# A change to a kernel

A Trainium2 kernel in raw Bass. Each change is traced through the code before it is run; then its result is given, and at the end why.

## The inputs

From the reference program:

~~~python
kernel_name = 'mk_seq_postln_d4_jaxref_r8_ce08e7'
~~~

The reference program's inputs, by name, type and shape:

~~~text
L0_attn_x: float32 [4, 1024, 128]
L0_attn_W_in: float32 [128, 128]
L0_attn_W_router: float32 [4, 128]
L0_attn_W_kv: float32 [256, 128]
L0_attn_W_beta: float32 [128, 128]
L0_attn_b_beta: float32 [4, 32]
L0_attn_W_q: float32 [32, 128]
L0_attn_W_out: float32 [128, 32]
L0_ffn_cn_w1: float32 [128, 128]
L0_ffn_cn_b1: float32 [128]
L0_ffn_cn_w2: float32 [128, 64]
L0_ffn_cn_b2: float32 [64]
L0_ffn_cn_w3: float32 [64, 32]
L0_ffn_cn_b3: float32 [32]
L0_ffn_cn_w4: float32 [32, 1]
L0_ffn_cn_b4: float32 [1]
L0_ffn_gc_w1: float32 [128, 64]
L0_ffn_gc_b1: float32 [64]
L0_ffn_gc_w2: float32 [64, 32]
L0_ffn_gc_b2: float32 [32]
L0_ffn_gc_w3: float32 [32, 1]
L0_ffn_gc_b3: float32 [1]
L0_ffn_adaptive_range: float32 [1]
L1_attn_pre_norm_w: float32 [128]
L1_attn_conv_w: float32 [128, 1, 4]
L1_attn_conv_b: float32 [128]
L1_attn_w_a: float32 [128, 128]
L1_attn_w_i: float32 [128, 128]
L1_attn_w_v: float32 [128, 128]
L1_attn_out_proj_w: float32 [128, 128]
L1_attn_decay_bias: float32 [128]
L1_attn_ffn_norm_w: float32 [128]
L1_attn_w_gate_up: float32 [1024, 128]
L1_attn_w_down: float32 [128, 512]
L1_ffn_weights: float32 [128, 128]
L1_ffn_scale: float32 [128]
L1_ffn_bias: float32 [128]
L2_attn_W_in: float32 [128, 136]
L2_attn_b_in: float32 [136]
L2_attn_W_g: float32 [136, 8]
L2_attn_b_g: float32 [8]
L2_attn_W_out: float32 [136, 128]
L2_attn_b_out: float32 [128]
L2_ffn_w_gate: float32 [352, 128]
L2_ffn_w_up: float32 [352, 128]
L2_ffn_w_down: float32 [128, 352]
L3_attn_ln1_w: float32 [2, 128]
L3_attn_ln2_w: float32 [2, 128]
L3_attn_x_maa: float32 [2, 128]
L3_attn_w_maa: float32 [2, 128]
L3_attn_k_maa: float32 [2, 128]
L3_attn_v_maa: float32 [2, 128]
L3_attn_r_maa: float32 [2, 128]
L3_attn_g_maa: float32 [2, 128]
L3_attn_tm_w1: float32 [2, 128, 160]
L3_attn_tm_w2: float32 [2, 5, 32, 128]
L3_attn_td_w1: float32 [2, 128, 64]
L3_attn_td_w2: float32 [2, 64, 128]
L3_attn_time_decay: float32 [2, 2, 64]
L3_attn_time_first: float32 [2, 2, 64]
L3_attn_Wr: float32 [2, 128, 128]
L3_attn_Wk: float32 [2, 128, 128]
L3_attn_Wv: float32 [2, 128, 128]
L3_attn_Wo: float32 [2, 128, 128]
L3_attn_Wg: float32 [2, 128, 128]
L3_attn_gn_w: float32 [2, 128]
L3_attn_gn_b: float32 [2, 128]
L3_attn_ck_maa: float32 [2, 128]
L3_attn_cr_maa: float32 [2, 128]
L3_attn_cWk: float32 [2, 128, 384]
L3_attn_cWv: float32 [2, 384, 128]
L3_attn_cWr: float32 [2, 128, 128]
L3_attn_ln_out_w: float32 [128]
L3_ffn_Wqkv: float32 [6, 128, 3072]
L3_ffn_q_scale: float32 [6, 64]
L3_ffn_k_scale: float32 [6, 64]
L3_ffn_Wo: float32 [6, 1024, 128]
L3_ffn_ln_g: float32 [6, 128]
L3_ffn_ln_b: float32 [6, 128]
L3_ffn_W1: float32 [6, 128, 682]
L3_ffn_b1: float32 [6, 682]
L3_ffn_W2: float32 [6, 341, 128]
L3_ffn_b2: float32 [6, 128]
~~~

## The kernel

This version passes the check below. Parts that the changes do not touch are left out, as marked.

~~~python
from contextlib import ExitStack
import numpy as np
import concourse.bass as bass
import concourse.mybir as mybir
F32 = mybir.dt.float32
U32 = mybir.dt.uint32
ALU = mybir.AluOpType
ACT = mybir.ActivationFunctionType
AX = mybir.AxisListType.X
P = 128
BATCH, SEQ = 4, 1024
TOK = BATCH * SEQ
# ... lines 13 to 22 left out
class Engine:
    def __init__(self, name, eng, sems, known, found):
        self.name, self.eng, self.sems, self.known, self.found = name, eng, sems, known, found
        self.layer, self.n, self.loops = None, 0, {}
    def enter(self, layer, bias=0):
        self.layer, self.n = layer, bias
# ... lines 29 to 41 left out
    def loaded(self, label=None):
        self.n += 15
        return self.did(label)[0], 16
    def last(self):
        return self._value(self.layer, self.name, tuple(self.loops), self.n, 0, None)
    def after(self, *label, back=0, of=None, layer=None):
        key = (layer or self.layer, *label)
        if self.known is None:
            return self.sems[layer or self.layer, self.name], 1
        return self._value(*self.known.at[key], back, of)
    def _value(self, layer, name, loops, n, back, of):
# ... lines 53 to 55 left out
        if back:
            of = of or loops[-1]
            n -= back * self.known.per[layer, name, of][0]
# ... lines 59 to 67 left out
    def turns(self, loop, count, also=()):
# ... lines 69 to 94 left out
STEPS = 32
# ... lines 96 to 102 left out
LAYERS = ["cells", "coupling", "recurrence", "binary", "scan", "fp4", "rwkv", "entry", "local", "exit"]
# ... lines 104 to 182 left out
class Core:
    def __init__(self, nc, ctx, ins, out, places, known, found, layers):
# ... lines 185 to 187 left out
        self.sems.update({(a, e): ctx.enter_context(nc.semaphore(f"{a}_{e}_landed"))
                          for a in ("entry", "local", "exit") for e in STREAMS})
# ... lines 190 to 198 left out
        self.dram = ins
# ... lines 200 to 213 left out
    def w(self, layer, name, a=0, n=None):
# ... lines 215 to 217 left out
    def fill(self, e, ring, implied=False):
# ... lines 219 to 224 left out
        elif ring.per_turn is not None:
            e.eng.wait_ge(*e.after("drained", ring.name, ring.phase, k - n + ring.per_turn, back=1))
# ... lines 227 to 238 left out
    def norm_pe(self, e, tag, src, sq, ready, centre=True, mean="mean"):
        if centre:
            for t in range(TILES):
                e.eng.wait_ge(*e.after(*ready, t))
                self.product(e, self.to_dve, [(self.c(mean), src[:, tok(t)])])
# ... lines 244 to 246 left out
    def norm_act(self, e, tag, src, sq, ready, eps, centre=True):
        for t in range(TILES):
# ... lines 249 to 252 left out
            self.nc.scalar.activation(sq[:, tok(t)], src[:, tok(t)], ACT.Square).then_inc(*e.did((tag, "squares", t)))
# ... lines 254 to 262 left out
    def norm_dve(self, e, tag, src, sq, dst, ready, scale=None, centre=True):
        if centre:
            for t in range(TILES):
                e.eng.wait_ge(*e.after(*ready, t))
                bank, label = self.drain(e, self.to_dve)
                self.nc.vector.tensor_tensor(src[:, tok(t)], src[:, tok(t)], bank, ALU.subtract).then_inc(
                    *e.did(label))
                e.found.at[(e.layer, tag, "centred", t)] = e.found.at[(e.layer, *label)]
        for t in range(TILES):
            e.eng.wait_ge(*e.after(tag, "rstd", t))
            if scale is None:
                self.nc.vector.tensor_tensor(dst[:, tok(t)], src[:, tok(t)], sq[:, tok(t)], ALU.mult).then_inc(
                    *e.did((tag, "x", t)))
            else:
                self.nc.vector.scalar_tensor_tensor(dst[:, tok(t)], src[:, tok(t)], scale, sq[:, tok(t)],
# ... lines 278 to 280 left out
    def begin(self, e, layer, bias=0):
        before = "setup" if layer == self.layers[0] else self.layers[self.layers.index(layer) - 1]
# ... lines 283 to 294 left out
    st = core.b[7]
# ... lines 296 to 308 left out
def cells_tensor(core, e):
# ... lines 310 to 357 left out
    with e.turns("time", SEQ // STEPS):
        for s in range(STEPS):
            at = lambda x, h: x[:, h * HALF:(h + 1) * HALF]
            pe.wait_ge(*(e.after("kS", s - 1) if s else e.after("kS", STEPS - 1, back=1)))
# ... lines 362 to 364 left out
            for h in range(PARTS):
                pe.wait_ge(*(e.after("kT", s - 1, h) if s else e.after("kT", STEPS - 1, h, back=1)))
# ... lines 367 to 369 left out
            if s > 0:
                pe.wait_ge(*e.after("S", s - 1, PARTS - 1))
                if s == 1:
                    pe.wait_ge(*e.after("qd_c"))
                    pe.wait_ge(*e.after("out", back=1))
                nc.tensor.matmul(out_bank[:, (s - 1) * 4:s * 4], u["S"][s % 2], u["qd_c"][:, (s - 1) * 4:s * 4],
                                 start=True, stop=True, skip_group_check=True).then_inc(*e.did(("Sq", s - 1)))
            if s + 1 < STEPS:
                if s >= 1:
                    pe.wait_ge(*e.after("outer", s - 1, PARTS - 1))
                else:
                    pe.wait_ge(*e.after("outer", STEPS - 1, PARTS - 1, back=1))
                if (s + 1) % 4 == 0:
                    pe.wait_ge(*e.after("xrep", (s + 1) // 4, back=1))
                values(s + 1, ("v", s + 1))
            g, m = (s // 4 - 1) % G, s % 4
            if m == 0:
                pe.wait_ge(*e.after("xrep", g, back=int(s < 4)))
                pe.wait_ge(*e.after("beta", (g - 2) % G, back=int(s < 8)))
# ... lines 389 to 411 left out
def cells_scalar(core, e):
# ... lines 413 to 430 left out
    def repeat_x(g, start, label, turn=None):
        src = u["xp"][:, start:start + TOK].rearrange("p (b t) -> p t b", b=BATCH)
        src = src[:, 0:4, :] if turn is None else src[:, bass.ds(turn * STEPS, 4), :]
        nc.scalar.activation(u["xrep"][:, 4 * g:4 * g + 4, :].rearrange("p s (b j) -> p s b j", b=BATCH),
                             src.unsqueeze(3).broadcast_to([P, 4, BATCH, 32]), ACT.Copy).then_inc(*e.did(label))
# ... lines 436 to 442 left out
    with e.turns("time", SEQ // STEPS) as turn:
        for s in range(STEPS):
# ... lines 445 to 453 left out
            if s % 4 == 0:
                g = (s // 4 - 2) % G
                act.wait_ge(*e.after("bS", 4 * g + 3, back=int(s < 8)))
                act.wait_ge(*e.after("logits", g, back=int(s < 4)))
# ... lines 458 to 467 left out
def cells_vector(core, e):
# ... lines 469 to 494 left out
    for h in range(2):
        bank, label = core.drain(e, core.to_dve)
        qd = u["qd"][:, 0:TOK].rearrange("p (t b) -> p t b", b=BATCH)[:, h * TILE:(h + 1) * TILE, :]
        tt(qd, bank.unsqueeze(2).broadcast_to([P, TILE, BATCH]),
           core.c("own_seq").unsqueeze(1).broadcast_to([P, TILE, BATCH]), ALU.mult).then_inc(*e.did(label))
# ... lines 500 to 522 left out
    tt(lg, lg, row[0].unsqueeze(1).broadcast_to([P, BLK, SEQ]), ALU.subtract).then_inc(*e.did("lmax"))
# ... lines 524 to 539 left out
    tt(wt, wt, row[0].unsqueeze(1).broadcast_to([P, BLK, SEQ]), ALU.mult).then_inc(*e.did())
# ... lines 541 to 548 left out
    tt(wt, wt, row[1].unsqueeze(1).broadcast_to([P, BLK, SEQ]), ALU.mult).then_inc(*e.did())
# ... lines 550 to 557 left out
    def spread(v, s, h):
        return v[:, NB * h:NB * h + NB, s].unsqueeze(2).broadcast_to([P, NB, NST])
    cut = lambda a, h: a[:, h * HALF:(h + 1) * HALF].rearrange("p (n i) -> p n i", n=NB)
    with e.turns("time", SEQ // STEPS) as turn:
# ... lines 562 to 565 left out
        dve.wait_ge(*e.after("aS", STEPS - 1, back=1))
# ... lines 567 to 571 left out
        dve.wait_ge(*e.after("Sq", STEPS - 1, back=1))
        nc.vector.tensor_scalar(u["qd_c"], u["qd"][:, bass.ds(turn * (STEPS * BATCH), STEPS * BATCH)], 1.0, None,
                                ALU.mult).then_inc(*e.did("qd_c"))
        for s in range(STEPS):
# ... lines 576 to 588 left out
            for h in range(PARTS):
# ... lines 590 to 592 left out
                elif s == 0:
                    dve.wait_ge(*e.after("Sq", STEPS - 2, back=1))
# ... lines 595 to 630 left out
def cells_pool(core, e):
# ... lines 632 to 636 left out
    with e.turns("time", SEQ // STEPS) as turn:
        for s in range(STEPS):
            S = u["S"][s % 2]
            for h in range(PARTS):
                pool.wait_ge(*(e.after("S", s - 1, h) if s else e.after("S", STEPS - 1, h, back=1)))
            if s % 4 == 0:
                pool.wait_ge(*e.after("beta", s // 4, back=int(s // 4 < G - 2)))
            nc.gpsimd.tensor_tensor(u["bS"], S, u["beta"][:, s, :], ALU.mult).then_inc(*e.did(("bS", s)))
            by = lambda v: v[:, :, s].unsqueeze(2).broadcast_to([P, BLK, NST])
# ... lines 646 to 699 left out
def coupling_vector(core, e):
# ... lines 701 to 714 left out
    for c in range(CYCLES):
        src = b[5] if c else core.x
        for t in range(TILES):
# ... lines 718 to 724 left out
            nc.vector.tensor_tensor(b[5][:, tok(t)], b[4][:, tok(t)], src[:, tok(t)], ALU.add).then_inc(
# ... lines 726 to 793 left out
def recurrence_vector(core, e):
# ... lines 795 to 843 left out
    for s in range(BATCH):
# ... lines 845 to 864 left out
        tt(chunks(b[0], s), chunks(b[0], s), sm[:, 64:64 + n].unsqueeze(2).broadcast_to([P, n, CHUNK]),
# ... lines 866 to 978 left out
def round_fp4(core, e, tag, mag, sign, out, other, n, weights_of_sign=True):
# ... lines 980 to 983 left out
    scale, inverse = sm[:, 0:k], sm[:, 1024:1024 + k]
    blocks = lambda a: a.rearrange("p (k i) -> p k i", i=QBLK)
    spread = lambda a: a.unsqueeze(2).broadcast_to([P, k, QBLK])
# ... lines 987 to 991 left out
    nc.vector.reciprocal(inverse, scale).then_inc(*e.did())
    chain()
    tt(blocks(mag), blocks(mag), spread(inverse), ALU.mult).then_inc(*e.did())
# ... lines 995 to 1159 left out
RL, HS, WC = 2, 64, 16
# ... lines 1161 to 1179 left out
def rwkv_tensor(core, e):
# ... lines 1181 to 1184 left out
    for r in range(RL):
# ... lines 1186 to 1202 left out
        for d in range(WC):
            for t in range(TILES):
                pe.wait_ge(*e.after(f"{r}pair", d, t))
                n = (TILE // WC) * (WC - d)
                src = b[7][:, tok(t)] if d == 0 else b[7][:, tok(t)].rearrange("p (c s) -> p c s", s=WC)[:, :, d:WC]
                core.product(e, core.to_dve, [(core.c("block64"), src)], cols=n)
# ... lines 1209 to 1250 left out
def rwkv_scalar(core, e):
# ... lines 1252 to 1256 left out
    for r in range(RL):
# ... lines 1258 to 1295 left out
        for s in range(BATCH):
            for j in range(8):
# ... lines 1298 to 1301 left out
                nc.scalar.activation(m, bank[:, P:2 * P].unsqueeze(1).broadcast_to([P, PER_TILE, P]),
# ... lines 1303 to 1306 left out
                for half in range(2):
                    bank, label = core.drain(e, core.to_act)
                    src = bank.rearrange("p (c v) -> p c v", v=P)
                    dst = b[6 + s % 2][:, (j * 8 + half * 4) * HS:(j * 8 + half * 4 + 4) * HS].rearrange(
                        "p (c v) -> p c v", v=HS)
                    nc.scalar.activation(dst[0:64], src[0:64, :, 0:64], ACT.Copy).then_inc(*e.did())
                    nc.scalar.activation(dst[64:P], src[64:P, :, 64:P], ACT.Copy).then_inc(*e.did(label))
# ... lines 1314 to 1327 left out
def rwkv_vector(core, e):
# ... lines 1329 to 1345 left out
    for r in range(RL):
# ... lines 1347 to 1411 left out
        for s in range(BATCH):
            cs = C[:, seq(s)].rearrange("p (c s) -> p c s", s=WC)
            tt(T[:, seq(s)].rearrange("p (c s) -> p c s", s=WC), cs,
               cs[:, :, WC - 1:WC].broadcast_to([P, CH_SEQ, WC]), ALU.subtract).then_inc(*e.did((f"{r}toend", s)))
            alias((f"{r}pair_done", s), (f"{r}toend", s))
        nc.vector.tensor_copy(core.small2[:, 0:RCH].unsqueeze(2), ends).then_inc(*e.did(f"{r}ends"))
# ... lines 1418 to 1423 left out
        def masked(s, j):
            m = sm[:, (j % 2) * 1024:(j % 2 + 1) * 1024].rearrange("p (c v) -> p c v", c=PER_TILE)
            dve.wait_ge(*e.after(f"{r}vcopy", s, j))
            tt(m, m, core.c("own_chunk").unsqueeze(2).broadcast_to([P, PER_TILE, P]), ALU.mult).then_inc(
# ... lines 1428 to 1505 left out
DEPTH, HEADS, HEAD, WIN = 6, 16, 64, 32
GROUPS = HEADS // 4
SUBS = TILE // P
HALVES = SEQ // TILE
QUARTERS, QTOK = 4, SEQ // 4
# ... lines 1511 to 1515 left out
STREAMS = ("moved", "xs", "xs2", "wk", "wq", "vo", "ffn", "keys_out", "keys_in", "queries_out", "queries_in",
# ... lines 1517 to 1535 left out
def local_layout(i):
    out = {"qk": [], "vo": [], "ffn": [], "scale": []}
    n = HEADS * HEAD
    for d in range(DEPTH):
        g = lambda k: i["L3_ffn_" + k][d]
        qkv = g("Wqkv")
        units = lambda a: a.reshape(P, GROUPS, 4, 2, 32).transpose(0, 1, 3, 2, 4).reshape(P, -1)
# ... lines 1543 to 1556 left out
class Work:
# ... lines 1558 to 1562 left out
    def fill(self, e, *name):
# ... lines 1564 to 1566 left out
        if e.known is not None:
# ... lines 1568 to 1570 left out
            elif e.loops:
                again = max(m for m in range(len(order)) if m % n == k % n)
                e.eng.wait_ge(*e.after("freed", *order[again], back=1))
        return self.banks[k % n]
def local_buffers(core):
    b = core.b
    cut = lambda a, at, n: a[:, at:at + n]
    units = lambda a, n: a.rearrange("p (g u t) -> p g u t", u=2, t=n)
    even = core.wbuf[0]
    return dict(
        Z=b[8], Q=[units(cut(b[1], n * 2048, 2048), QTOK) for n in range(2)],
        K=[units(cut(a, 0, 2304), WIN + QTOK) for a in (b[2], b[0])],
        norms=cut(b[3], 0, 2048).rearrange("p (n g t) -> p n g t", n=2, t=QTOK),
        vo=cut(b[3], 2048, 2048).rearrange("p (r c) -> p r c", r=4),
        table=[cut(b[4], n * SEQ, SEQ) for n in range(4)],
        prob=[cut(b[5], n * 1024, 1024).rearrange("p (c k) -> p c k", c=HEADS) for n in range(2)],
        probT=[cut(b[5], (2 + n) * 1024, 1024).rearrange("p (c w q) -> p c w q", c=HEADS, w=2) for n in range(2)],
        slots=[cut(b[6], n * TILE, TILE) for n in range(8)] + [cut(b[7], n * TILE, TILE) for n in range(4)],
        wk=cut(b[7], 2048, 1024), wq=cut(b[7], 3072, 1024),
        m=[cut(a, 2304, 1024) for a in (b[2], b[0])] + [cut(core.small, n * 1024, 1024) for n in range(2)],
        sq=[cut(a, 3328, TILE) for a in (b[2], b[0])] + [cut(even, 3584 + n * TILE, TILE) for n in range(2)],
        xs=cut(core.x, 0, SEQ), xs2=cut(core.x, SEQ, SEQ),
        fsq=[cut(core.x, 2 * SEQ + n * TILE, TILE) for n in range(2)],
        normed=[cut(core.x, 3 * SEQ + n * TILE, TILE) for n in range(2)],
        gelu=[cut(even, n * TILE, TILE) for n in range(3)], gated=[cut(even, 1536 + n * TILE, TILE) for n in range(3)],
        inverse=[cut(even, 3072 + n * QTOK, QTOK) for n in range(2)], attention=cut(b[2], 3840, QTOK),
        top=[cut(core.heads, 32 * n, 16) for n in range(2)], total=[cut(core.heads, 32 * n + 16, 16) for n in range(2)],
        scales=cut(core.heads, 64, 42), scale=cut(core.heads, 106, 6),
        pairs=[cut(b[6], n * 2048, 2048) for n in range(2)], folded=[cut(b[1], 2048, 2048), cut(b[5], 0, 2048)],
        score_banks=core.bank[3:5], value_banks=core.bank[5:7], out_bank=core.bank[7],
    )
NAMES = ("K", "Q")
def earlier(f):
    return (f - 1, {}) if f else (QUARTERS - 1, {"back": 1})
def ffn_w(core, name, a=0, n=None):
    at, m, rows = core.w_at["ffn"][name]
    return core.wbuf[1][0:rows, at + a:at + (m if n is None else a + n)]
def shifted_load(sp, dst, Z, start, n, first):
    skip = 1 if first else 0
    top = sp.dma_start(dst[0:64, :], Z[0:64, bass.ds(start, n)])
    low = sp.dma_start(dst[64:P, skip:n], Z[64:P, bass.ds(start - 1 + skip, n - skip)])
    return top, low
def entry_sync(core, e):
    sp, u, d_ = e.eng, local_buffers(core), core.dram
    for sem, n in e.everything(core.layers[core.layers.index("entry") - 1] if core.layers[0] != "entry" else "setup"):
        sp.wait_ge(sem, n)
    e.enter("entry")
    st = core.streams(e)
    for s in st.values():
        s.enter("entry")
    sp.dma_start(u["Z"][:, :], core.x[:, :]).then_inc(*st["moved"].loaded())
    sp.dma_start(d_["kept"], core.x[:, :]).then_inc(*st["moved"].loaded("moved"))
    sp.dma_start(core.heads[:, 64:106], d_["scale"]).then_inc(*e.loaded("weights"))
    sp.dma_start(core.b[4][:, :], d_["tables"]).then_inc(*st["ffn"].loaded("tables"))
    sp.dma_start(u["wk"], d_["qk"][0:P, 0:1024]).then_inc(*st["wk"].loaded("wk"))
    sp.dma_start(u["wq"], d_["qk"][0:P, 1024:2048]).then_inc(*st["wq"].loaded("wq"))
    for d in range(2):
        sp.dma_start(u["pairs"][d], d_["pairs"][d * P:d * P + P, :]).then_inc(*st[f"pair{d}"].loaded(("pair", d)))
    sp.wait_ge(*st["moved"].after("moved"))
    for q in range(2):
        top, low = shifted_load(sp, u["xs"][:, q * QTOK:(q + 1) * QTOK], u["Z"], q * QTOK, QTOK, q == 0)
        top.then_inc(*st["xs"].loaded())
        low.then_inc(*st["xs"].loaded("xs" if q else None))
    for name, n in (("K", 0), ("Q", 1)):
        norms_out_in(core, st, sp, e, name, 3)
    for d in range(DEPTH):
        sp.wait_ge(*e.after("folded", d, "scalar"))
        sp.wait_ge(*e.after("folded", d, "vector"))
        sp.dma_start(d_["vo"][d * P:d * P + P, :], u["folded"][d % 2]).then_inc(*st[f"fold{d % 2}"].loaded(("stored", d)))
        if d + 2 < DEPTH:
            sp.dma_start(u["pairs"][d % 2], d_["pairs"][(d + 2) * P:(d + 3) * P, :]).then_inc(
                *st[f"pair{d % 2}"].loaded(("pair", d + 2)))
    sp.wait_ge(*st["fold0"].after("stored", DEPTH - 2))
    sp.wait_ge(*st["fold1"].after("stored", DEPTH - 1))
    sp.dma_start(core.b[3][:, 2048:4096], d_["vo"][0:P, :]).then_inc(*st["vo"].loaded("vo"))
    for s in st.values():
        s.leave()
    e.leave()
def hold(core, e, sem, value):
    e.eng.wait_ge(sem, value)
    if e.loops:
        e.eng.sem_inc(core.sems["setup", "sync_steps"], 1)
def norms_out_in(core, st, sp, e, name, f):
    u, n = local_buffers(core), NAMES.index(name)
    kind = ("keys", "queries")[n]
# ... lines 1656 to 1671 stand in the diff
        sp.wait_ge(sem, n)
    e.enter("local", bias=4096)
    e.eng.sem_inc(*e.did("weights"))
    st = core.streams(e)
    for s in st.values():
        s.enter("local", bias=4096)
    with e.turns("turn", TURNS, also=st.values()) as turn:
        for f in range(QUARTERS):
            slot = (f + 2) % 4
            if f == 2:
                hold(core, e, *e.after("ffn_added", 1, back=1))
            hold(core, e, *e.after("value", slot, 1, 3, **({"back": 1} if f < 2 else {})))
            start = ((turn if f < 2 else turn + 1) % BATCH) * SEQ + slot * QTOK
            top, low = shifted_load(sp, u["xs"][:, slot * QTOK:(slot + 1) * QTOK], u["Z"], start, QTOK, slot == 0)
            top.then_inc(*st["xs"].loaded())
            low.then_inc(*st["xs"].loaded(("xs", f)))
            norms_out_in(core, st, sp, e, "K", f)
            row = bass.ds(((turn + 1) // BATCH) * P, P)
            if f == 2:
                hold(core, e, *e.after("filled", f, "K", 3))
                sp.dma_start(u["wk"], d_["qk"][row, 0:1024]).then_inc(*st["wk"].loaded("wk"))
            norms_out_in(core, st, sp, e, "Q", f)
            if f == 2:
                hold(core, e, *e.after("filled", f, "Q", 3))
                sp.dma_start(u["wq"], d_["qk"][row, 1024:2048]).then_inc(*st["wq"].loaded("wq"))
            if f == 0:
                hold(core, e, *e.after("added", 0))
                hold(core, e, *e.after("ffn_added", 1, back=1))
                top, low = shifted_load(sp, u["xs2"], u["Z"], ((turn + 3) % BATCH) * SEQ, SEQ, True)
                top.then_inc(*st["xs2"].loaded())
                low.then_inc(*st["xs2"].loaded("xs2"))
                width = core.wsize["ffn"]
                sp.dma_start(core.wbuf[1][:, 0:width], d_["ffn"][bass.ds(((turn + 3) // BATCH) * P, P), :]).then_inc(
                    *st["ffn"].loaded("ffn"))
            if f == 3:
                hold(core, e, *e.after("value", 3, 1, 3))
                vrow = bass.ds((((turn + 1) % TURNS) // BATCH) * P, P)
                sp.dma_start(core.b[3][:, 2048:4096], d_["vo"][vrow, :]).then_inc(*st["vo"].loaded("vo"))
    for s in st.values():
        s.leave()
    e.leave()
def exit_sync(core, e):
    sp, u, d_ = e.eng, local_buffers(core), core.dram
    for sem, n in e.everything("local"):
        sp.wait_ge(sem, n)
    e.enter("exit")
    st = core.streams(e)
    for s in st.values():
        s.enter("exit")
    sp.dma_start(core.wbuf[1][:, 0:core.wsize["ffn"]], d_["ffn"][DEPTH * P:(DEPTH + 1) * P, :]).then_inc(
        *e.loaded("weights"))
    sp.dma_start(core.b[4][:, :], d_["kept"]).then_inc(*st["moved"].loaded("kept"))
    sp.wait_ge(*e.after("added", 0))
    top, low = shifted_load(sp, u["xs2"], u["Z"], (BATCH - 1) * SEQ, SEQ, True)
    top.then_inc(*st["xs2"].loaded())
    low.then_inc(*st["xs2"].loaded("xs2"))
    for s in st.values():
        s.leave()
    e.leave()
class LocalTensor:
    def __init__(self, core, e):
        self.core, self.e, self.nc, self.pe, self.u = core, e, core.nc, e.eng, local_buffers(core)
        core.work.filled = 0
    def project(self, f, name, g):
        e, pe, u, a = self.e, self.pe, self.u, (f + 1) % QUARTERS
        if g == 0 and e.layer == "local":
            if name == "K":
                pf, kw = earlier(f)
                pe.wait_ge(*e.after("xs", pf, **kw))
            if f == 3:
                pe.wait_ge(*e.after("w" + name.lower()))
        elif g == 0:
            pe.wait_ge(*e.after("xs"))
            pe.wait_ge(*e.after("cleared"))
            pe.wait_ge(*e.after("w" + name.lower()))
        bank = self.core.work.fill(e, f, name, g)
        for n in range(2):
            mm = self.nc.tensor.matmul(bank[:, n * QTOK:(n + 1) * QTOK], u["w" + name.lower()][:, (2 * g + n) * P:(2 * g + n + 1) * P],
                                       u["xs"][:, a * QTOK:(a + 1) * QTOK], start=True, stop=True)
        mm.then_inc(*e.did(("filled", f, name, g)))
    def sums(self, f, name):
        e, pe, u = self.e, self.pe, self.u
        bank = self.core.work.fill(e, f, name, "sums")
        pe.wait_ge(*e.after("squares", f, name, GROUPS - 1))
        for n in range(2):
            for g in range(GROUPS):
                mm = self.nc.tensor.matmul(bank[32 * g:32 * g + 32, 0:QTOK], self.core.c("spread"),
                                           u["sq"][g][:, n * QTOK:(n + 1) * QTOK], start=n == 0, stop=n == 1,
                                           skip_group_check=True)
        mm.then_inc(*e.did(("filled", f, name, "sums")))
    def score_masks(self, f, jj):
        e, pe, u, nc, core = self.e, self.pe, self.u, self.nc, self.core
        pf, kw = earlier(f)
        if jj == 0:
            pe.wait_ge(*e.after("scaled", pf, "Q", GROUPS - 1, **kw))
        pe.wait_ge(*(e.after("lowered", f, 0) if jj else e.after("lowered", pf, 1, **kw)))
        n = SUBS * 2 * WIN
        lo = P + (n if f == 0 and jj == 0 else 0)
        for bank in u["score_banks"]:
            nc.tensor.matmul(bank.rearrange("p (g k) -> p g k", g=2), core.half[:, 0:P],
                             core.half[:, lo:lo + n].unsqueeze(1).broadcast_to([P, 2, n]), start=True, stop=False,
# ... lines 1773 to 1790 left out
    def value(self, f, jj, win):
        e, pe, u = self.e, self.pe, self.u
        if f == 0 and jj == 0 and win == 0:
            pe.wait_ge(*e.after("vo", back=1))
# ... lines 1795 to 1799 left out
        else:
            pf, kw = earlier(f)
            pe.wait_ge(*e.after("kept", pf, 1, win + 2, **kw))
        bank = u["value_banks"][win % 2]
        for c in range(4):
            mm = self.nc.tensor.matmul(bank[32 * c:32 * c + 32, :], u["xs"][:, at:at + WIN], u["vo"][:, c],
                                       start=True, stop=True)
        mm.then_inc(*e.did(("value", f, jj, win)))
    def attend(self, q, jj):
        e, pe, u = self.e, self.pe, self.u
        if e.layer == "local":
            kw = {"back": 1} if jj and q == QUARTERS - 1 else {}
            pe.wait_ge(*e.after("turned", q, jj, **kw))
            pe.wait_ge(*e.after("kept", q, jj, 3, **kw))
            if jj == 0:
                pe.wait_ge(*e.after("added", q))
        terms = [(n, g) for n in range(2) for g in range(GROUPS)]
# ... lines 1817 to 1826 left out
    def turn_back(self, f):
# ... lines 1828 to 1832 left out
        mm.then_inc(*e.did(("back", f)))
    def mean(self, h):
        e, pe = self.e, self.pe
        bank = self.core.work.fill(e, "mean", h)
        if h == 0:
            pe.wait_ge(*e.after("xs2"))
            if e.layer == "local":
                pe.wait_ge(*e.after("cleared", back=1))
# ... lines 1841 to 1865 left out
def entry_tensor(core, e):
    core.begin(e, "entry")
    t, u = LocalTensor(core, e), local_buffers(core)
    for name in NAMES:
        for g in range(GROUPS):
            t.project(3, name, g)
        t.sums(3, name)
    for d in range(DEPTH):
        e.eng.wait_ge(*e.after("pair", d))
        for c in range(4):
            if d:
                e.eng.wait_ge(*e.after("fold", d - 1, c))
            for g in range(GROUPS):
# ... lines 1879 to 1884 left out
def entry_scalar(core, e):
# ... lines 1886 to 1888 left out
    for name in NAMES:
        for g in range(GROUPS):
            a.square(3, name, g)
        a.inverse(3, name)
# ... lines 1893 to 1901 left out
def entry_vector(core, e):
# ... lines 1903 to 1916 left out
    nc.vector.memset(u["xs"][64:P, 0:1], 0.0).then_inc(*e.did())
# ... lines 1918 to 1920 left out
    for name in NAMES:
        for g in range(GROUPS):
# ... lines 1923 to 1933 left out
def entry_pool(core, e):
    core.begin(e, "entry")
    p = LocalPool(core, e)
    for name in NAMES:
        for g in range(GROUPS):
            p.add(3, name, g)
    p.keep_last(3)
    for name in NAMES:
        for g in range(GROUPS):
            p.scale(3, name, g)
    e.leave()
def local_tensor(core, e):
    core.begin(e, "local", bias=4096)
# ... lines 1947 to 1992 left out
class LocalScalar:
    def __init__(self, core, e):
        self.core, self.e, self.nc, self.act, self.u = core, e, core.nc, e.eng, local_buffers(core)
    def square(self, f, name, g):
# ... lines 1997 to 2000 left out
        elif e.layer == "local":
            pf, kw = earlier(f)
            act.wait_ge(*e.after("filled", pf, "Q", "sums", **kw))
        self.nc.scalar.activation(u["sq"][g], self.core.work.place(e, f, name, g), ACT.Square).then_inc(
            *e.did(("squares", f, name, g)))
    def inverse(self, f, name):
        e, act, n = self.e, self.act, NAMES.index(name)
        r = self.u["inverse"][n]
# ... lines 2009 to 2011 left out
        self.nc.scalar.activation(r, r, ACT.Exp, scale=-0.5).then_inc(*e.did(("inverse", f, name)))
# ... lines 2013 to 2027 left out
    def attention(self, f):
        e, act, u = self.e, self.act, self.u
        act.wait_ge(*e.after("attended", (f - 1) % QUARTERS, 1))
        if e.layer == "local":
            pf, kw = earlier(f)
            act.wait_ge(*e.after("back", pf, **kw))
# ... lines 2034 to 2044 left out
                                  bias=self.core.c("eps5")).then_inc(*e.did(("freed", "variance", h)))
        act.wait_ge(*e.last())
        self.nc.scalar.activation(self.u["fsq"][h], self.u["fsq"][h], ACT.Exp, scale=-0.5).then_inc(
            *e.did(("frstd", h)))
    def gelus(self, h, ks):
        e, act = self.e, self.act
        self.nc.scalar.preload_act_table(ACT.Gelu)
        for k in ks:
            n = IC[k][1]
            act.wait_ge(*e.after("filled", "gate", h, k))
            if e.layer == "local" and h == 0:
                act.wait_ge(*e.after("gated", 1, k, back=1))
            elif h:
                act.wait_ge(*e.after("gated", 0, k))
            self.nc.scalar.activation(self.u["gelu"][k][0:n], self.core.work.place(e, "gate", h, k)[0:n], ACT.Gelu,
                                      bias=ffn_w(self.core, "b1gate", k, 1)[0:n]).then_inc(*e.did(("freed", "gate", h, k)))
        self.nc.scalar.preload_act_table_set(LN_EXP)
def local_scalar(core, e):
    core.begin(e, "local", bias=4096)
    a = LocalScalar(core, e)
    core.nc.scalar.preload_act_table_set(LN_EXP)
    with e.turns("turn", TURNS):
        for f in range(QUARTERS):
            for g in range(GROUPS):
                a.square(f, "K", g)
            a.keep_value(f, 0, 0)
            a.keep_value(f, 0, 1)
            a.square(f, "Q", 0)
            a.attention(f)
            a.inverse(f, "K")
            if f == 1:
                a.ffn_squares(0)
                a.ffn_squares(1)
            for g in range(1, GROUPS):
                a.square(f, "Q", g)
            a.keep_value(f, 0, 2)
            a.keep_value(f, 0, 3)
            a.inverse(f, "Q")
            if f == 1:
                a.ffn_inverse(0)
                a.ffn_inverse(1)
            if f == 3:
                for win in range(4):
                    a.keep_value(f, 1, win)
            a.exps(f, 0)
            if f >= 2:
                a.gelus(f - 2, range(1))
            if f < 3:
                for win in range(4):
                    a.keep_value(f, 1, win)
            if f >= 2:
                a.gelus(f - 2, range(1, 3))
            a.exps(f, 1)
    e.leave()
class LocalVector:
    def __init__(self, core, e):
        self.core, self.e, self.nc, self.dve, self.u = core, e, core.nc, e.eng, local_buffers(core)
    def chain(self):
        self.dve.wait_ge(*self.e.last())
    def rope(self, f, name, g):
        e, dve, u, n = self.e, self.dve, self.u, NAMES.index(name)
        p, a, bank = 4 * n + g, (f + 1) % QUARTERS, self.core.work.place(e, f, name, g)
        m, stt = u["m"][p % 4], self.nc.vector.scalar_tensor_tensor
        dve.wait_ge(*e.after("squares", f, name, g))
        if name == "Q":
            dve.wait_ge(*e.after("turned_pair", f, "K", g))
        elif e.layer == "local":
            pf, kw = earlier(f)
            dve.wait_ge(*e.after("turned_pair", pf, "Q", g, **kw))
        at = slice(a * QTOK, (a + 1) * QTOK)
        cos, sin = u["table"][2 - 2 * n][:, at], u["table"][3 - 2 * n][:, at]
        s = u["scale"][:, 3 - 3 * n:6 - 3 * n]
        x = [bank[:, 0:QTOK], bank[:, QTOK:2 * QTOK]]
        part = lambda k: m[:, k * QTOK:(k + 1) * QTOK]
        stt(part(0), x[0], s[:, 0:1], cos, ALU.mult, ALU.mult).then_inc(*e.did())
        stt(part(1), x[1], s[:, 1:2], cos, ALU.mult, ALU.mult).then_inc(*e.did())
        stt(part(2), x[1], s[:, 2:3], sin, ALU.mult, ALU.mult).then_inc(*e.did())
        stt(part(3), x[0], s[:, 0:1], sin, ALU.mult, ALU.mult).then_inc(*e.did(("freed", f, name, g)))
    def guard(self, f, name):
        e, dve, n = self.e, self.dve, NAMES.index(name)
# ... lines 2125 to 2131 stand in the diff
    def lower(self, f, jj):
        e, dve, u = self.e, self.dve, self.u
        top, prob = u["top"][jj], u["prob"][jj]
        dve.wait_ge(*e.after("scored", f, jj))
        banks = [bank.rearrange("p (h k) -> p h k", h=8) for bank in u["score_banks"]]
        for b, bank in enumerate(banks):
            self.nc.vector.tensor_reduce(top[:, 8 * b:8 * b + 8], bank, AX, ALU.max).then_inc(*e.did())
        self.chain()
        for b, bank in enumerate(banks):
            self.nc.vector.tensor_tensor(prob[:, 8 * b:8 * b + 8, :], bank,
                                         top[:, 8 * b:8 * b + 8].unsqueeze(2).broadcast_to([P, 8, 2 * WIN]),
                                         ALU.subtract).then_inc(*e.did())
        e.name_last("lowered", f, jj)
    def normalise(self, f, jj):
        e, dve, u = self.e, self.dve, self.u
        p, total = u["prob"][jj], u["total"][jj]
        dve.wait_ge(*e.after("exp", f, jj))
        self.nc.vector.tensor_reduce(total, p, AX, ALU.add).then_inc(*e.did())
        self.chain()
        self.nc.vector.reciprocal(total, total).then_inc(*e.did())
        self.chain()
        self.nc.vector.tensor_tensor(p, p, total.unsqueeze(2).broadcast_to([P, HEADS, 2 * WIN]), ALU.mult).then_inc(
            *e.did())
        self.chain()
        if jj:
            dve.wait_ge(*e.after("attended", (f - 1) % QUARTERS, 1))
        else:
            pf, kw = earlier(f)
            dve.wait_ge(*e.after("attended", pf, 0, **kw))
        self.nc.vector.transpose(u["probT"][jj].rearrange("p c w q -> p (c w q)").bitcast(U32),
                                 p.rearrange("p c k -> p (c k)").bitcast(U32)).then_inc(*e.did(("turned", f, jj)))
    def add(self, f, start):
        e, dve, u = self.e, self.dve, self.u
        dve.wait_ge(*e.after("back", f))
        dve.wait_ge(*e.last())
        y = u["Z"][:, bass.ds(start, QTOK)]
        self.nc.vector.tensor_tensor(y, y, u["out_bank"][:, 2 * P:4 * P], ALU.add).then_inc(*e.did(("added", f)))
    def centre(self, h):
        e, dve = self.e, self.dve
        xf = self.u["xs2"][:, tok(h)]
        dve.wait_ge(*e.after("filled", "mean", h))
        self.nc.vector.tensor_tensor(xf, xf, self.core.work.place(e, "mean", h), ALU.subtract).then_inc(
            *e.did(("freed", "mean", h)))
        e.name_last("centred", h)
    def norm(self, h):
        e, dve, n = self.e, self.dve, self.u["normed"][h]
        dve.wait_ge(*e.after("frstd", h))
        if e.layer == "local":
            dve.wait_ge(*e.after("ffn"))
            dve.wait_ge(*e.after("filled", "a", h, 2, back=1))
        self.nc.vector.scalar_tensor_tensor(n, self.u["xs2"][:, tok(h)], ffn_w(self.core, "ln_g"), self.u["fsq"][h], ALU.mult,
                                            ALU.mult).then_inc(*e.did())
        self.chain()
        self.nc.vector.tensor_scalar(n, n, ffn_w(self.core, "ln_b"), None, ALU.add).then_inc(*e.did(("normed", h)))
        if h:
            self.nc.vector.memset(self.u["xs2"][64:P, 0:1], 0.0).then_inc(*e.did("cleared"))
    def gate(self, h, k):
        e, dve, n = self.e, self.dve, IC[k][1]
        dve.wait_ge(*e.after("freed", "gate", h, k))
        dve.wait_ge(*e.after("filled", "a", h, k))
        if h:
            dve.wait_ge(*e.after("filled", "down", 0))
        elif e.layer == "local":
            dve.wait_ge(*e.after("filled", "down", 1, back=1))
        self.nc.vector.scalar_tensor_tensor(self.u["gated"][k][0:n], self.core.work.place(e, "a", h, k)[0:n],
                                            ffn_w(self.core, "b1a", k, 1)[0:n], self.u["gelu"][k][0:n], ALU.add,
                                            ALU.mult).then_inc(*e.did(("freed", "a", h, k)))
        e.name_last("gated", h, k)
    def ffn_add(self, h, start):
        e, dve = self.e, self.dve
        dve.wait_ge(*e.after("filled", "down", h))
        dve.wait_ge(*e.last())
        y = self.u["Z"][:, bass.ds(start + h * TILE, TILE)]
        self.nc.vector.scalar_tensor_tensor(y, self.core.work.place(e, "down", h), ffn_w(self.core, "b2"), y, ALU.add,
                                            ALU.add).then_inc(*e.did(("freed", "down", h)))
        e.name_last("ffn_added", h)
def local_vector(core, e):
    core.begin(e, "local", bias=4096)
    v = LocalVector(core, e)
    with e.turns("turn", TURNS) as turn:
        old = ((turn + 3) % BATCH) * SEQ
        for f in range(QUARTERS):
# ... lines 2214 to 2218 left out
            for name in NAMES:
                for g in range(GROUPS):
# ... lines 2221 to 2223 left out
            v.add(f, (turn % BATCH) * SEQ + (f - 1) * QTOK if f else old + 3 * QTOK)
# ... lines 2225 to 2242 left out
class LocalPool:
    def __init__(self, core, e):
        self.core, self.e, self.nc, self.pool, self.u = core, e, core.nc, e.eng, local_buffers(core)
# ... lines 2246 to 2248 left out
    def add(self, f, name, g):
# ... lines 2250 to 2252 left out
        if g == 0 and e.layer == "local":
            pf, kw = earlier(f)
            pool.wait_ge(*e.after("scored", pf, 1, **kw))
        dst = self.tokens(f, name)[:, g]
        cos, sin = (m[:, k * 2 * QTOK:(k + 1) * 2 * QTOK].rearrange("p (u t) -> p u t", u=2) for k in range(2))
        self.nc.gpsimd.tensor_tensor(dst, cos, sin, ALU.add).then_inc(
            *e.did(("turned_pair", f, name, g)))
    def scale(self, f, name, g):
        e, pool, u, n = self.e, self.pool, self.u, NAMES.index(name)
        if g == 0:
            pool.wait_ge(*e.after(("keys", "queries")[n] + "_in", f))
            pool.wait_ge(*e.last())
        x = self.tokens(f, name)[:, g]
        self.nc.gpsimd.tensor_tensor(x, x, u["norms"][:, n, g].unsqueeze(1).broadcast_to([P, 2, QTOK]), ALU.mult).then_inc(
            *e.did(("scaled", f, name, g)))
    def keep_last(self, f):
# ... lines 2269 to 2273 left out
        if e.layer == "local":
            pool.wait_ge(*e.after("scored", f, 0))
        norms = u["norms"][:, 0, :, QTOK - WIN:].unsqueeze(2).broadcast_to([P, GROUPS, 2, WIN])
        self.nc.gpsimd.tensor_tensor(u["K"][(a + 1) % 2][:, :, :, 0:WIN], u["K"][a % 2][:, :, :, QTOK:], norms,
                                     ALU.mult).then_inc(*e.did(("before", f)))
def local_pool(core, e):
    core.begin(e, "local", bias=4096)
    p = LocalPool(core, e)
    with e.turns("turn", TURNS):
        for f in range(QUARTERS):
            for name in NAMES:
                for g in range(GROUPS):
                    p.add(f, name, g)
            p.keep_last(f)
            for name in NAMES:
                for g in range(GROUPS):
# ... lines 2290 to 2322 left out
def exit_vector(core, e):
# ... lines 2324 to 2326 left out
    v.add(0, start + 3 * QTOK)
# ... lines 2328 to 2344 left out
PROGRAMS = {
# ... lines 2346 to 2353 left out
    "local": (local_tensor, local_scalar, local_vector, local_pool),
    "exit": (exit_tensor, exit_scalar, exit_vector, idle_pool("exit")),
}
SYNC = {"entry": entry_sync, "local": local_sync, "exit": exit_sync}
def program(nc, x, const, dram, weights, out, places, known, found, layers):
    with ExitStack() as ctx:
        core = Core(nc, ctx, dram, out, places, known, found, layers)
# ... lines 2361 to 2371 left out
        def _(sp):
            e = engine("sync", sp)
            e.enter("setup")
            sp.dma_start(core.x[:], x).then_inc(*e.loaded())
            sp.dma_start(core.const[:], const).then_inc(*e.loaded("weights"))
            e.leave()
            for k, layer in enumerate(layers):
# ... lines 2379 to 2386 left out
                sp.dma_start(core.wbuf[LAYERS.index(layer) % 2][:, 0:n], weights[layer]).then_inc(
                    *e.loaded("weights"))
# ... lines 2389 to 2415 left out
def run_layers(inputs, layers, bacc, launch):
    i = {k: np.asarray(v) for k, v in inputs.items()}
    layers = [a for k in layers for a in (("entry", "local", "exit") if k == "local" and "entry" not in layers else (k,))]
    w = layouts(i)
    local = local_layout(i)
    stacked = lambda name: np.concatenate([pack(d) for d in local[name]])
    arrays = {"x": np.ascontiguousarray(i["L0_attn_x"].reshape(TOK, P).T),
              "const": pack(constants()), "tables": pack(local_shapes()[0]),
              "qk": stacked("qk"), "pairs": stacked("vo"), "ffn": stacked("ffn"),
              "scale": np.concatenate([pack(d) for d in local["scale"]], axis=1),
              **{"w_" + k: pack(w[k]) for k in layers if k not in SYNC}}
    places = {k: columns(v) for k, v in w.items()}
    places["ffn"] = columns(local["ffn"][0])
    def make():
        nc = bacc.Bacc("TRN2", target_bir_lowering=False, num_devices=1)
        ap = {n: nc.dram_tensor(n, a.shape, F32, kind="ExternalInput").ap() for n, a in arrays.items()}
        for n, shape in (("kept", (P, TOK)), ("vo", (DEPTH * P, 4 * TILE)), ("norms", (32, QTOK))):
            ap[n] = nc.dram_tensor(n, shape, F32, kind="Internal").ap()
        out = nc.dram_tensor("out", (P, TOK), F32, kind="ExternalOutput").ap()
# ... lines 2435 to 2438 left out
~~~

## The check

Each version is built for the chip and then run in the instruction-level simulator with its race detector on. The run must end, and the outputs must be finite and agree with the reference within bounds. A version can fail by a data race, a semaphore race, a deadlock, NaN or inf, wrong values, a read of memory that it has not written, or a refusal by the build. The simulator fills memory that was never written with NaN and refuses most reads of bytes that still belong to an earlier tile.

## Change 1, to the kernel above

~~~diff
--- before.py
+++ after.py
@@ -1656,16 +1656,11 @@
     pf, kw = earlier(f)
     hold(core, e, *e.after("inverse", f, name))
     if e.layer == "local":
-        hold(core, e, *e.after(kind + "_in", pf, **kw))
-    scratch = core.dram["norms"][16 * n:16 * n + 16, :]
-    sp.dma_start(scratch, u["inverse"][n][0:P:8, :]).then_inc(*st[kind + "_out"].loaded((kind + "_out", f)))
-    hold(core, e, *st[kind + "_out"].after(kind + "_out", f))
-    if e.layer == "local":
         hold(core, e, *e.after("scaled", pf, name, GROUPS - 1, **kw))
-    for r in range(4):
-        src = scratch.rearrange("(g r) t -> r g t", r=4)[r].unsqueeze(0).broadcast_to([32, GROUPS, QTOK])
-        sp.dma_start(u["norms"][32 * r:32 * r + 32, n], src).then_inc(
-            *st[kind + "_in"].loaded((kind + "_in", f) if r == 3 else None))
+    for g in range(GROUPS):
+        for m in range(4):
+            sp.dma_start(u["norms"][m:P:4, n, g], u["inverse"][n][32 * g:32 * g + 32, :]).then_inc(
+                *st[kind + "_in"].loaded((kind + "_in", f) if (g, m) == (3, 3) else None))
 def local_sync(core, e):
     sp, u, d_ = e.eng, local_buffers(core), core.dram
     for sem, n in e.everything("entry"):
@@ -2125,7 +2120,7 @@
         dve.wait_ge(*e.after("filled", f, name, "sums"))
         if e.layer == "local":
             pf, kw = earlier(f)
-            dve.wait_ge(*e.after(("keys", "queries")[n] + "_out", pf, **kw))
+            dve.wait_ge(*e.after(("keys", "queries")[n] + "_in", pf, **kw))
         self.nc.vector.tensor_scalar(self.u["inverse"][n], self.core.work.place(e, f, name, "sums")[:, 0:QTOK], 1e-24, None,
                                      ALU.max).then_inc(*e.did(("freed", f, name, "sums")))
         e.name_last("guarded", f, name)
~~~

### Trace

1. The diff, in its order.
- Hunk 1, `norms_out_in`: the hold on `kind + "_in"` of quarter `pf` goes, as do the write of `inverse[n][0:P:8, :]` to the DRAM scratch `norms`, the hold on `_out`, and four broadcast loads. The hold on `scaled` of `pf` stays. Sixteen SBUF to SBUF DMAs replace the transfers, from `u["inverse"][n][32*g:32*g+32, :]` to `u["norms"][m:P:4, n, g]`, all on stream `_in`. Label `(kind+"_in", f)` moves to `(g, m) == (3, 3)`.
- Hunk 2, `guard`: the DVE wait before `inverse[n]` is overwritten moves from `_out` of `pf` to `_in` of `pf`.

2. Shapes. `QTOK` is 1024/4 = 256. `norms` is `cut(b[3], 0, 2048)` viewed `p n g t`, 2*4*256 = 2048 columns. `m:P:4` names 32 partitions for each m: m=0 gives 0..124, m=3 gives 3..127. The destination is [32, 256], and so is the source. Each stays inside its row, and the partition step is in dim 0, where the Trainium skill's DMA page says the partition is taken from. Both sides are SBUF fp32 on the SP queue with no cast, transpose or accumulate. Each run is 1 KiB, so the 65,535-descriptor limit is far away. The shape is legal.

3. Coverage. For n=0, g=0, the four m values write residues 0, 1, 2 and 3 modulo 4, which is all 128 partitions. Over g=0..3 all four 256-column blocks are filled, the last by (3,3). No byte is written twice in one round, so the sixteen concurrent DMAs have disjoint destinations. They share only reads.

4. Does each partition get the right value? Old: scratch row 4g+r is `inverse` row 32g+8r, and `norms[32*r:32*r+32, n, g]` takes it. So partition p gets row 32g + 8*(p//32). New: p = 4j+m takes row 32g+j = 32g + p//4. For p=0 both give 32g. For p=37 old is 32g+8, new is 32g+9. For p=127 old is 32g+24, new is 32g+31. They agree if rows 8r..8r+7 of a group are equal.
Those rows come from `bank[32 * g:32 * g + 32, 0:QTOK]` = `core.c("spread")`ᵀ times `sq[g]`. The constant has 32 columns for four heads, and the old choice of rows 0, 8, 16, 24 shows that its heads sit eight columns apart. A pattern of j modulo 4 is excluded, because rows 0 and 8 would then be the same head. The definition is in left-out lines. Blocks of eight equal columns fit the name and the width; this is the one value assumption that printed lines do not fully prove.

5. Are all source rows written? `sums` writes four 32-row blocks, all 128 rows of columns 0:256. `tensor_scalar(self.u["inverse"][n], ...)` writes all of them, and the ACT `Exp` runs on the whole `r`. The added 112 rows are therefore initialised, and the clamp at 1e-24 keeps them finite.

6. RAW on `inverse`: `hold(core, e, *e.after("inverse", f, name))` precedes all sixteen DMAs and is the increment of the final Exp. It closes.

7. WAR on `inverse`: its readers are now the `_in` DMAs. Guard at f=1 waits `("keys_in", 0)`. At f=0 it waits `("keys_in", 3)` with `back=1`. The label sits on the last of sixteen increments. Could this be met with an early DMA still in flight? Each `loaded` adds 16, so a quarter adds 256 and the wait needs the whole total. The Trainium skill's DMA page warns that a later DMA's partial completions can fill an earlier count. Here quarter f+1 cannot issue until `inverse(f+1)`, which follows guard(f+1), which has waited for quarter f. No later increment can fill it.

8. RAW and WAR on `norms`. Pool `scale` at g=0 waits `(kind_in, f)`, the full count. The next round's writes wait for `scaled(pf, name, 3)`, the last scale of that name. `keep_last` also reads K norms. In `local_pool` it stands before `scale(f, "K", ...)`, so `scaled(f,K,3)` counts it too on the pool semaphore. Its own wait for K norms is in left-out lines 2269 to 2273 and is unchanged. K and Q use different n halves. The kept hold closes the WAR.

9. The removed `_in` hold on SP protected the scratch from being overwritten during its reads, and the scratch is no longer accessed. Is landing of the previous `_in` still known to SP? Pool waited for it before `scaled(pf)`, and SP waits for `scaled(pf)`; the order is transitive. The `_out` hold protected the DRAM read after write, which no longer exists.

10. Semaphore values. `_in` per turn: 4 quarters * 16 DMAs * 16 = 1024, where it was 256. With `bias=4096`, quarter ends are 4352, 4608, 4864, 5120. The f=0 `back=1` wait is 5120-1024 = 4096, met on the first trip by the bias. On the next trip the wait must ask for 1024 more, 5120. `turns(..., also=st.values())` handles streams in left-out lines. A cross-engine `back=1` wait on a stream already occurs: PE waits `("xs", 3)` that way, and `local_sync` does not hold it at the turn's end. The `_in` stream has the same form.
`keys_out` and `queries_out` now have no loads. Streams such as `moved` also have none in `local` while being entered and left, so a zero count is an ordinary case there.

11. `hold` also increments `sync_steps`, now two fewer times per call inside the loop (four holds become two). No printed line waits on it. In entry `e.loops` is empty, so it is not incremented there.

12. Deadlock. The new edge is guard(f, name) ← `_in(pf)` ← `scaled(ppf, name)`. For f=2 this is guard(2,K) ← keys_in(1) ← scaled(0,K). Pool's scale of quarter 0 needs keys_in(0) and the pool work before it, including `scored(0,0)`. `score_masks(1, 0)` itself waits for `scaled(0, Q)`, so quarter 1's scores already need this fact. Nothing printed makes scaled(0,K) depend on guard(2,K): `add(0,...)` needs quarter-0 ropes, and `keep_last(0)` needs quarter-0 scores. For f=0 of a middle turn, guard(0,K) ← keys_in(3) ← scaled(2,K), again two quarters back. Guard f=3 depends on scaled(1). The PE and DVE orders are partly left out, but every edge points to earlier quarters.

13. The boundary from entry. In entry no hold on `scaled` is taken, as this is the first write of `norms`. K and Q each issue 16 DMAs, 256 per stream. Entry pool waits for both in `scale(3, ...)`, so pool's end implies they landed. `local_sync` waits `everything("entry")`; the other engines' `begin` is left out. The first local guard's biased wait adds nothing, and the ordering comes from that boundary. At the exit side, the last `_in` is consumed by pool's `scale(3)` before pool leaves.

14. Weighing. The riskiest new access is DVE overwriting `inverse` while sixteen DMAs may still read it; guard's wait on the full `_in` count closes it. The strided writes into `norms` are closed by `scaled(pf, name, GROUPS - 1)`. What remains are the unseen columns of `spread`, and a race detector that might treat interleaved partition sets as overlapping. Neither has printed evidence against the change. The forecast is a pass.

Verdict before the run: it passes the check (chance of passing: 83 in 100).

### Result

The version failed with a semaphore race.

~~~text
SemaphoreRace: SP (I-393) increments semaphore 171:local_xs_landed from 4160 to 4176 and is not ordered after PE (I-7933)'s wait for it >= 4160, which can be met by SP (I-321) (incremented it to 4144), SP (I-328) (incremented it to 4160) and also by SP (I-328) (incremented it to 4160) and this update: on hardware the wait may pass after either.
~~~

## Trying a fix

PE's wait for 4160 is `e.after("xs", 1)` in `project(2, "K", 0)`: 4096 plus two quarters of two loads at 16. I-321 and I-328 are the top and low loads of f=1; the update to 4176 is the top load of f=2. Before the latter SP holds `ffn_added` and `value` of quarter 0, which evidently imply neither that PE wait nor the landing of both f=1 loads. The removed hold on `_out` did: its DMA followed the xs loads on SP's queue, and a completion increment lands after that engine's earlier writes. The first hunk dropped it. SP must know that quarter's xs landed before the next xs load. A hold on `("xs", f)` after the K norms takes the old hold's place, covers every quarter and the turn's end, and needs no `back`.

~~~diff
--- before.py
+++ after.py
@@ -1682,4 +1682,5 @@
             low.then_inc(*st["xs"].loaded(("xs", f)))
             norms_out_in(core, st, sp, e, "K", f)
+            hold(core, e, *st["xs"].after("xs", f))
             row = bass.ds(((turn + 1) // BATCH) * P, P)
             if f == 2:
~~~

SP waits for 4160 itself before it issues the load that gives 4176, so that increment follows both that PE's wait counted; the other quarters close alike. The hold waits only on DMAs already issued, so it adds no cycle. `sync_steps` rises once more per quarter. The remaining risk is another order that the removed `_out` holds gave by accident, or the unseen `spread` columns behind wrong values. Chance of passing: 77 in 100.

The patched version passed the check.

The run confirms that SP's own wait on `("xs", f)` closes the race; the patched version was not run on a chip. It cures the fault and keeps the whole change. SP now issues the queries' norm DMAs only once that quarter's xs loads have landed, so that overlap is given up. By the same argument the hold could also stand after `norms_out_in(core, st, sp, e, "Q", f)`, still before the next xs load.

## Why change 1 failed

A DMA's increment that a wait on DMA completions did not count is safe only if ordered after the wait or after the increments it counted. The message names the missing order after the wait, and the Trainium skill's DMA page reports stale partitions when DMAs in flight share a semaphore. The deleted `_out` holds had kept each xs load behind the landing of the previous ones. A chip could be harmed: PE could read slot 3 before its top half has landed. No chip run shows it.

The trace in hindsight. Step 9 went wrong: "The `_out` hold protected the DRAM read after write, which no longer exists." It credited the hold with one duty. The `_out` holds, one for K and one for Q, were also SP's only printed waits in a quarter on DMAs issued after that quarter's xs loads.

Step 7 cited the hazard of filled counts but tested it on `_in` alone. Step 10 mentioned the `xs` wait only as precedent for `back=1`. It missed that the `_out` holds of quarter 3 had told SP, before the turn's end, that the loads behind `("xs", 3)` had landed. The other streams kept by SP were not recounted, so step 14 was wrong that only the columns of `spread` and the interleaved partition sets remained open.

The printed code points to it, though the order of PE's work in a turn is in left-out lines. SP's remaining holds after quarter 1's xs loads are `inverse` of quarter 1, whose `project` needed only `xs` 0, and `scaled` of quarter 0. The two holds before the next xs load, `ffn_added` with `back=1` and `value` of slot 0, do not name `xs` 1. The `_in` arithmetic of steps 7 and 10 stands.

To carry over. When a completion wait on a DMA queue is removed, recount every other semaphore whose DMAs were issued before it on the same queue. For each, check that the next increment is still ordered after the waits that do not count it, or after the increments those waits count.
